# A change to a kernel

A Trainium2 kernel in raw Bass. Each change is traced through the code before it is run; then its result is given, and at the end why.

## The inputs

From the reference program:

~~~python
kernel_name = 'mk_perceiver_d2_seqx_r4_c846f5'
~~~

The reference program's inputs, by name, type and shape:

~~~text
x: float32 [4, 256, 256]
ctx_1024: float32 [4, 4096, 256]
L0_xattn_w_q: float32 [256, 256]
L0_xattn_b_q: float32 [256]
L0_xattn_w_k: float32 [256, 256]
L0_xattn_b_k: float32 [256]
L0_xattn_w_v: float32 [256, 256]
L0_xattn_b_v: float32 [256]
L0_xattn_w_o: float32 [256, 256]
L0_xattn_b_o: float32 [256]
L0_attn_Wqkv_w: float32 [768, 256]
L0_attn_Wqkv_b: float32 [768]
L0_attn_conv_w: float32 [256, 256, 3]
L0_attn_conv_b: float32 [256]
L0_attn_out_w: float32 [256, 256]
L0_attn_out_b: float32 [256]
L0_ffn_Wqkv: float32 [6, 256, 3072]
L0_ffn_q_scale: float32 [6, 64]
L0_ffn_k_scale: float32 [6, 64]
L0_ffn_Wo: float32 [6, 1024, 256]
L0_ffn_ln_g: float32 [6, 256]
L0_ffn_ln_b: float32 [6, 256]
L0_ffn_W1: float32 [6, 256, 1364]
L0_ffn_b1: float32 [6, 1364]
L0_ffn_W2: float32 [6, 682, 256]
L0_ffn_b2: float32 [6, 256]
L1_xattn_Wq: float32 [256, 256]
L1_xattn_Wk: float32 [256, 256]
L1_xattn_Wv: float32 [256, 256]
L1_xattn_Wo: float32 [256, 256]
L1_xattn_bo: float32 [256]
L1_attn_conv_w: float32 [256, 4]
L1_attn_Wq: float32 [256, 128]
L1_attn_Wkg: float32 [256, 128]
L1_attn_Wv: float32 [256, 256]
L1_attn_Wg: float32 [256, 256]
L1_attn_bg: float32 [256]
L1_attn_Wout: float32 [256, 256]
L1_attn_aug_balance: float32 [128]
L1_ffn_gate_w: float32 [64, 256]
L1_ffn_gate_bias: float32 [64]
L1_ffn_w_gate: float32 [64, 256, 128]
L1_ffn_w_up: float32 [64, 256, 128]
L1_ffn_w_down: float32 [64, 128, 256]
~~~

## The kernel

This version passes the check below. Parts that the changes do not touch are left out, as marked.

~~~python
from contextlib import ExitStack
import numpy as np
import concourse.bass as bass
from concourse import mybir
F32 = mybir.dt.float32
F32R = mybir.dt.float32r
ALU = mybir.AluOpType
ACT = mybir.ActivationFunctionType
AX = mybir.AxisListType
P = 128
B, S, D = 4, 256, 256
N = B * S
NT = N // P
KC = D // P
H = 16
SK = 4096
# ... lines 17 to 21 left out
        self.sem, self.step, self.base, self.n = sem, step, 0, 0
# ... lines 23 to 25 left out
class Waits:
    def __init__(self, engine):
        self.engine, self.passed = engine, {}
    def wait_ge(self, flow, n):
        value = flow.base + n * flow.step
        if n > 0 and self.passed.get(flow.sem.name, 0) < value:
            self.engine.wait_ge(flow.sem, value)
            self.passed[flow.sem.name] = value
class Core:
    def __init__(self, nc, ctx):
        self.nc, self.ctx, self.flows = nc, ctx, {}
    def flow(self, name, step=1):
        if name not in self.flows:
            self.flows[name] = Flow(self.ctx.enter_context(self.nc.semaphore(name)), step)
# ... lines 40 to 42 left out
    def begin(self):
        for f in self.flows.values():
# ... lines 45 to 65 left out
def even(*jobs):
    ticks = max(n for _, n, _ in jobs)
    taken = [0] * len(jobs)
    out = []
    for tick in range(ticks):
        for n, (job, steps, late) in enumerate(jobs):
            start = late * ticks
            due = steps * (tick + 1 - start) / (ticks - start)
            while taken[n] < due:
                out += next(job, ())
                taken[n] += 1
    for job, _, _ in jobs:
# ... lines 78 to 80 left out
def round_robin(*jobs):
    jobs = list(jobs)
    while jobs:
        for job in list(jobs):
            got = next(job, None)
            if got is None:
                jobs.remove(job)
# ... lines 88 to 165 left out
        super().__init__(c)
        self.out, self.stored = out, c.dma_flow("stored")
    def sp(self, sp):
        on = Waits(sp)
        sp.dma_start(self.out.rearrange("b (q p) d -> p (b q) d", p=P),
                     self.c.x[:, :, :]).then_inc(*self.stored.one())
        on.wait_ge(self.stored, 1)
PARTS = ((0, 0), (0, 1), (1, 0))
class Cross(Stage):
    KB = 1024
    CH = 512
    PC = 512
    NKB = SK // KB
    ITEMS = B * NKB
    DH = D // H
    ROWS = 3 * DH
    ALL_ROWS = ROWS + 2
    KEY_PART, QUERY_PART = (0, 1, 0), (0, 0, 1)
    KT = KB // P
    QUADS = H // 4
    SLOTS = QUADS * KT
    VW = DH + 1
    NU = 3
# ... lines 189 to 195 stand in the diff
        self.ins = dict(ctx_t=ctx_t, wq=wq, wk=wk, wv=wv, wo=wo, bq=bq, bk=bk, bv=bv, bo=bo)
        self.kscratch, self.load = kscratch, load
        KB, KT, VW, NKB, CH = self.KB, self.KT, self.VW, self.NKB, self.CH
        with ExitStack() as ctx:
            def sb(n, shape, dt=F32):
                return ctx.enter_context(nc.sbuf_tensor(f"{name}_{n}", shape, dt))
            def ps(n, shape, dt=F32):
                return ctx.enter_context(nc.psum_tensor(f"{name}_{n}", shape, dt))
            self.q_base = sb("q_base", [P, H // 2, N], F32R)
            self.wp = sb("wp", [P, 2, 2, KC, D], F32R)
            self.wq_sb, self.wo_sb = sb("wq", [P, KC, D]), sb("wo", [P, KC, D])
            self.bias_k, self.bias_q = sb("bias_k", [P, KC]), sb("bias_q", [P, 2, KC])
            self.bv_sb, self.bo_sb = sb("bv", [P, D]), sb("bo", [P, D])
            self.ks = [sb(f"ks{u}", [P, 4, KB], F32R) for u in range(self.NU)]
            self.vs = sb("vs", [P, self.NV, KT, H, VW])
            self.cx, self.cxp = sb("cx", [P, 2, KC, CH]), sb("cxp", [P, 2, 2, KC, CH], F32R)
            self.k32, self.kp = sb("k32", [P, 2, self.PC]), sb("kp", [P, 2, 2, self.PC], F32R)
            self.o_all = sb("o_all", [P, NKB, 2, H, VW])
            self.ex = sb("ex", [P, self.NE, 4, S])
            self.o_sb = sb("o_sb", [P, 2, S])
            self.att, self.at = sb("att", [P, 2, D]), sb("at", [P, KC, S])
            self.m_part = sb("m_part", [P, 2, 2, H, 2])
            self.m_blk2 = sb("m_blk", [P, 2, NKB, 2, H])
            self.m_neg, self.m_cols = sb("m_neg", [P, 2, 2, 4]), sb("m_cols", [P, 2, 2, 8])
            self.m_rows = sb("m_rows", [8, 2, S], F32R)
            self.w_blk = sb("w_blk", [P, NKB, 2, H])
            self.m_all, self.acc, self.rec = sb("m_all", [P, 2, 4]), sb("acc", [P, 2, 4, VW]), sb("rec", [P, 2, 4])
            self.xt = sb("xt", [P, KC, N])
            self.units = [ps(f"unit{i}", [P, 2, 512]) for i in range(self.UNITS)]
            self.pv, self.side = ps("pv", [P, 512]), ps("side", [P, 512])
# ... lines 226 to 232 left out
        self.w_high, self.w_low, self.bias_done = f("w_high"), f("w_low"), f("xa_bias_done")
        self.rstd_done = f("xa_rstd_done")
        self.cx_in = [d(f"in{i}") for i in range(2)]
        self.cx_high, self.cx_low = f("x_high"), f("x_low")
        self.kp_out = [d(f"out{i}") for i in range(2)]
        self.ks_in = [d(f"in{2 + i}") for i in range(self.NU)]
        self.rest_in = d("in17")
        self.q_in = [d(f"in{5 + b}") for b in range(B)]
        self.m_in = [d(f"in{9 + g}") for g in range(self.QUADS)]
        self.ones, self.ones_in = f("xa_ones"), d("small_in")
        self.normed, self.turned, self.rest = f("normed"), f("turned"), f("half")
        self.xt_dve, self.xt_act = f("xt_dve"), f("xt_act")
        self.full, self.dve_out, self.act_out = f("xa_full"), f("xa_dve_out"), f("xa_act_out")
        self.k_parts = f("xa_k_parts")
        self.sc_full, self.ex_done, self.pv_done = f("up_full"), f("l_xt"), f("down_full")
        self.o_done, self.m_best, self.m_done = f("y_out"), f("best_done"), f("placed")
        self.w_sub, self.w_exp = f("xa_w_sub"), f("xa_w_exp")
        self.o_chain, self.att_done = f("xa_o_chain"), f("l_y")
        self.var_ready, self.x_chain = f("var_ready"), f("x_chain")
        self.plan = self.steps()
        self.count_uses()
    def keys(self, i, mt):
# ... lines 255 to 265 stand in the diff
        queries = [("turn",), ("query", 0, 0), ("query", 0, 1)]
        if self.load is None:
            out = [("norm",), ("turn",), ("weights",), ("ones",), ("ctx", 0), ("ctx", 1)]
            out += queries[1:] + [("split", 0), ("split", 1)] + keys + [("stack_k", 0), ("stack_q", 0), ("rest_k",)]
        else:
            out = [("weights",), ("ctx", 0), ("load",), ("ctx", 1), ("ones",), ("split", 0), ("stats",)]
# ... lines 272 to 321 stand in the diff
    def count_uses(self):
        self.use, self.place_of, self.away, self.before, self.chunk = {}, {}, {}, {}, {}
        count = {"dve": 0, "act": 0}
        done, unit, side, early = {}, 0, 0, 0
        started = weighed = False
        self.beside, last = {}, None
        first = [("side", self.side)] + [(f"{n}", self.units[2][:, n, :]) for n in range(2)]
        for step in self.plan:
            kind = step[0]
            started = started or kind == "max"
            if kind in ("key", "query"):
                self.chunk[step] = len(self.chunk)
            if kind in ("max", "scores"):
                n = unit % self.UNITS
                names, place = [f"{2 * n - 4}", f"{2 * n - 3}"], self.units[n]
                unit += 1
            elif kind in ("key", "query") and not started:
                name, place = first[early % 3]
                names, early = [name], early + 1
            elif kind in ("key", "value", "query") and not weighed:
                names, place = (["side"], self.side) if side % 2 else (["pv"], self.pv)
                side += 1
            elif kind in ("key", "value", "query", "max_rows", "turn_out", "project_out"):
                names, place = ["side"], self.side
            elif kind == "gather":
                names, place = ["side"], self.side[:, S:2 * S]
                if last[0] == "max_rows":
                    self.beside[last] = step
            elif kind == "weigh" and not weighed:
# ... lines 351 to 354 left out
            if kind != "scores":
                engine = "dve" if kind in ("max", "project_out") else "act"
# ... lines 357 to 362 left out
            beside = kind == "gather" and last[0] == "max_rows"
# ... lines 364 to 367 left out
    def split_of(self, step):
        n, width = self.chunk[step], self.PC if step[0] == "key" else S
# ... lines 370 to 373 left out
    def last_value(self, m):
        return "value", m // 2, 2 * (m % 2) + 1
    def stack(self, sp, unit, cols, arrived):
        for j, part in enumerate(self.KEY_PART):
            for odd in range(2):
                row = 64 * odd + self.DH * j
                sp.dma_start(self.ks[unit % self.NU][row:row + self.DH, :, cols].bitcast(F32),
                             self.kscratch[unit, part, :, cols]
                             .rearrange("(h r d) n -> r d h n", r=2, d=self.DH)[odd]).then_inc(*arrived.one())
# ... lines 383 to 389 left out
    def sp(self, sp):
        x, on, c = self, Waits(sp), self.c
        ins = x.ins
        for step in x.plan:
# ... lines 394 to 416 left out
            elif kind == "ctx":
                m, = a
                i, ch = divmod(m, 2)
                b, kb = divmod(i, x.NKB)
                at = kb * x.KB + ch * x.CH
# ... lines 422 to 427 left out
            elif kind == "key" or kind == "query":
                n = x.chunk[step]
                on.wait_ge(x.k_parts, 2 * n + 2)
                if kind == "key":
                    i, mt, at = a
                    unit, width = 2 * i + mt, x.PC
                else:
                    at, mt = a
                    unit, width = 2 * x.ITEMS + mt, S
                sp.dma_start(x.kscratch[unit, :, :, at * width:(at + 1) * width].rearrange("c p n -> p c n"),
                             x.kp[:, n % 2, :, 0:width].bitcast(F32)).then_inc(*x.kp_out[n % 2].one())
            elif kind == "stack_q":
                b, = a
                for mt in range(2):
                    x.staged(on, ("query", b, mt))
                for mt in range(2):
                    for j, part in enumerate(x.QUERY_PART):
                        for odd in range(2):
                            row = 64 * odd + x.DH * j
                            sp.dma_start(x.q_base[row:row + x.DH, 4 * mt:4 * mt + 4,
                                                  b * S:(b + 1) * S].bitcast(F32),
                                         x.kscratch[2 * x.ITEMS + mt, part, :, b * S:(b + 1) * S]
                                         .rearrange("(h r d) n -> r d h n", r=2, d=x.DH)[odd]
                                         ).then_inc(*x.q_in[b].one())
            elif kind == "stack_k":
                unit, = a
                u = unit % x.NU
                if u == x.NU - 1:
                    on.wait_ge(x.ones_in, 2 * x.NU)
                if unit >= x.NU:
                    on.wait_ge(x.sc_full, 16 * (unit - x.NU) + 16)
                for j in range(x.KB // x.PC if unit else 1):
                    x.staged(on, ("key", unit // 2, unit % 2, j))
                x.stack(sp, unit, slice(0, x.KB if unit else x.CH), x.ks_in[u])
            elif kind == "rest_k":
                x.staged(on, ("key", 0, 0, 1))
                x.stack(sp, 0, slice(x.CH, x.KB), x.rest_in)
            elif kind == "max_rows":
                n, = a
                i, g = divmod(n, 4)
                b = i // x.NKB
# ... lines 469 to 471 left out
                for r in range(4):
                    odd, pair = divmod(r, 2)
                    row = 64 * odd + x.ROWS
                    sp.dma_start(x.q_base[row:row + 2, 2 * g + pair, b * S:(b + 1) * S].bitcast(F32),
                                 x.m_rows[2 * r:2 * r + 2, n % 2, :].bitcast(F32)).then_inc(*x.m_in[g].one())
    def pool(self, pool):
# ... lines 478 to 485 left out
        for step in x.plan:
            kind, *a = step
            if kind == "split":
# ... lines 489 to 498 left out
            elif kind == "key" or kind == "query":
# ... lines 500 to 506 left out
            elif kind == "place_max":
                n, = a
                i, g = divmod(n, 4)
                b, kb = divmod(i, x.NKB)
# ... lines 511 to 515 left out
                pool.tensor_scalar(neg, x.m_blk2[:, b % 2, kb, :, 4 * g:4 * g + 4], -1.0, None,
                                   ALU.mult).then_inc(*x.m_done.one())
                on.wait_ge(x.m_done, 3 * n + 1)
                if n >= 2:
                    on.wait_ge(x.full, x.use["max_rows", n - 2] + 1)
# ... lines 521 to 525 left out
    def act(self, act):
        x, on = self, Waits(act)
        DH = x.DH
        for step in x.plan:
            kind, *a = step
            if step in x.use and kind not in ("max", "project_out"):
# ... lines 532 to 535 left out
            elif kind == "split":
# ... lines 537 to 542 left out
            elif kind == "key" or kind == "query":
# ... lines 544 to 547 left out
                src = bank[:, 0:x.PC if kind == "key" else S]
                if kind == "key" and x.ins["bk"] is not None:
                    mt = a[1]
                    on.wait_ge(x.wq_in, 3)
                    act.activation(out, src, ACT.Identity,
                                   bias=x.bias_k[:, mt:mt + 1]).then_inc(*x.act_out.one())
                elif kind == "query" and x.ins["bq"] is not None:
                    mt = a[1]
                    on.wait_ge(x.bias_done, 1)
                    act.activation(out, src, ACT.Identity, bias=x.bias_q[:, 1, mt:mt + 1],
                                   scale=0.25).then_inc(*x.act_out.one())
                else:
                    act.activation(out, src, ACT.Copy,
                                   scale=0.25 if kind == "query" else 1.0).then_inc(*x.act_out.one())
            elif kind == "value":
# ... lines 563 to 569 left out
            elif kind == "max_rows":
# ... lines 571 to 575 left out
            elif kind == "scores":
# ... lines 577 to 582 left out
            elif kind == "weigh":
                n, = a
                if n % 8 == 7:
                    m = n // 8
                    on.wait_ge(x.pv_done, n + 1)
                    if m >= 2:
                        on.wait_ge(x.full, x.use["gather", m - 2] + 1)
                    act.activation(x.o_sb[:, m % 2, :], x.pv[:, 0:S], ACT.Copy).then_inc(*x.o_done.one())
            elif kind == "gather":
                m, = a
                i, g = divmod(m, 4)
                b, kb = divmod(i, x.NKB)
# ... lines 595 to 598 left out
                act.activation(x.o_all[:, kb, :, 4 * g:4 * g + 4, :],
                               bank.rearrange("p (q h v) -> p q h v", q=2, h=4)[:, :, :, 0:x.VW],
                               ACT.Copy).then_inc(*x.act_out.one())
            elif kind == "place_max":
                m, = a
                i, g = divmod(m, 4)
                b, kb = divmod(i, x.NKB)
                if kb == x.NKB - 1:
# ... lines 607 to 609 left out
            elif kind == "turn_out":
# ... lines 611 to 613 left out
    def dve(self, dve):
        x, on, c = self, Waits(dve), self.c
        DH, VW, NKB = x.DH, x.VW, x.NKB
        for step in x.plan:
# ... lines 618 to 633 left out
            elif kind == "split":
# ... lines 635 to 640 left out
            elif kind == "stack_k" and a[0] == 0:
# ... lines 642 to 648 left out
            elif kind == "max":
# ... lines 650 to 654 left out
                dve.tensor_reduce(x.m_part[:, i % 2, qt, 2 * pair:2 * pair + 2, ch:ch + 1],
                                  x.place_of[step][:, :, :], AX.X, ALU.max).then_inc(*x.dve_out.one())
            elif kind == "place_max":
                n, = a
                i, g = divmod(n, 4)
                b, kb = divmod(i, NKB)
# ... lines 661 to 665 left out
                dve.tensor_tensor(m_blk[:, kb, :, :], x.m_part[:, i % 2, :, hs, 0],
                                  x.m_part[:, i % 2, :, hs, 1], ALU.max).then_inc(*x.m_best.one())
                if kb == NKB - 1:
                    on.wait_ge(x.m_best, n + 1)
                    dve.tensor_reduce(x.m_all[:, :, :].rearrange("p q (h o) -> p q h o", o=1),
                                      m_blk.rearrange("p k q h -> p q h k"), AX.X,
                                      ALU.max).then_inc(*x.w_sub.one())
                    on.wait_ge(x.w_sub, x.w_sub.n)
                    all4 = (x.m_all[:, :, :].rearrange("p (o q) h -> p o q h", o=1)
                            .to_broadcast([P, NKB, 2, 4]))
                    dve.tensor_tensor(x.w_blk[:, :, :, hs], m_blk, all4, ALU.subtract).then_inc(*x.w_sub.one())
            elif kind == "combine":
# ... lines 678 to 680 left out
                if part == 0:
                    ob = x.o_all[:, :, :, hs, :].rearrange("p k q h v -> p (k q) h v")
                    wb = (x.w_blk[:, :, :, hs].rearrange("p k q (h o) -> p (k q) h o", o=1)
                          .to_broadcast([P, NKB * 2, 4, VW]))
                    on.wait_ge(x.w_exp, n + 1)
                    on.wait_ge(*x.away["gather", 4 * (NKB * b + NKB - 1) + g])
                    dve.tensor_tensor(ob, ob, wb, ALU.mult).then_inc(*x.o_chain.one())
                elif part == 1:
                    on.wait_ge(x.o_chain, x.o_chain.n)
                    dve.tensor_reduce(x.acc[:, :, :, :].rearrange("p q h v -> p q (h v)")
                                      .rearrange("p q (w o) -> p q w o", o=1),
                                      x.o_all[:, :, :, hs, :].rearrange("p k q h v -> p q (h v) k"), AX.X,
                                      ALU.add).then_inc(*x.o_chain.one())
                else:
# ... lines 695 to 697 left out
                    if b:
                        on.wait_ge(x.full, x.use["turn_out", b - 1] + 1)
# ... lines 700 to 712 left out
            elif kind == "project_out":
# ... lines 714 to 724 left out
    def max_of(self, t):
        i, s = divmod(t, self.SLOTS)
        return i, 2 * (s // 8) + s // 2 % 2, s % 2, s // 4 % 2
    def pe(self, pe):
        x, on, c = self, Waits(pe), self.c
        KT, NKB = x.KT, x.NKB
        for step in x.plan:
# ... lines 732 to 739 left out
            elif kind == "query":
                b, mt = a
# ... lines 742 to 744 left out
                for k in range(KC):
                    mm = pe.matmul(bank[:, 0:S], x.wq_sb[:, k, mt * P:(mt + 1) * P],
                                   x.xt[:, k, b * S:(b + 1) * S], start=(k == 0), stop=(k == KC - 1))
                mm.then_inc(*x.full.one())
            elif kind == "key":
                i, mt, j = a
# ... lines 751 to 753 left out
                for k in range(KC):
                    for wpart, xpart in PARTS:
                        mm = pe.matmul(bank[:, :], x.wp[:, 0, wpart, k, mt * P:(mt + 1) * P],
# ... lines 757 to 759 left out
            elif kind == "value":
# ... lines 761 to 773 left out
            elif kind == "scores":
                n, = a
                quad, kt = divmod(n, KT)
                i, g = divmod(quad, 4)
                b, unit = i // NKB, quad // 2
                on.wait_ge(x.m_in[g], 4 * (i + 1))
                on.wait_ge(x.ones_in, 2 * x.NU)
                for pair in range(2):
                    for odd in range(2):
                        rows = slice(64 * odd, 64 * odd + x.ALL_ROWS)
                        mm = pe.matmul(bank[:, odd, pair * S:pair * S + S],
                                       x.ks[unit % x.NU][rows, 2 * (g % 2) + pair, kt * P:(kt + 1) * P],
                                       x.q_base[rows, 2 * g + pair, b * S:(b + 1) * S], start=True, stop=True)
                mm.then_inc(*x.sc_full.one())
            elif kind == "max":
                t, = a
                i, pair, qt, ch = x.max_of(t)
                b, unit = i // NKB, 2 * i + pair // 4
# ... lines 792 to 794 left out
                on.wait_ge(x.ks_in[unit % x.NU], 6 * (unit // x.NU + 1))
                if ch:
                    on.wait_ge(x.rest_in, 6)
                for odd in range(2):
                    rows = slice(64 * odd, 64 * odd + x.ROWS)
                    mm = pe.matmul(bank[:, odd, :],
                                   x.q_base[rows, pair, b * S + qt * P:b * S + (qt + 1) * P],
                                   x.ks[unit % x.NU][rows, pair % 4, ch * 512:(ch + 1) * 512],
                                   start=True, stop=True)
                mm.then_inc(*x.full.one())
            elif kind == "weigh":
                n, = a
                quad, kt = divmod(n, KT)
                i, g = divmod(quad, 4)
                on.wait_ge(x.ex_done, n + 1)
                on.wait_ge(*x.away["value", i, kt // 2])
                if kt == 0:
                    on.wait_ge(x.o_done, quad)
                for j in range(4):
                    mm = pe.matmul(x.pv[32 * j:32 * j + x.VW, 0:S], x.vs[:, i % x.NV, kt, 4 * g + j, :],
                                   x.ex[:, n % x.NE, 2 * (j % 2) + j // 2, :], start=(kt == 0),
                                   stop=(kt == KT - 1))
                mm.then_inc(*x.pv_done.one())
            elif kind == "gather":
# ... lines 819 to 824 left out
            elif kind == "max_rows":
# ... lines 826 to 830 left out
            elif kind == "turn_out":
# ... lines 832 to 841 left out
            elif kind == "project_out":
                b, = a
                on.wait_ge(*x.away["turn_out", b])
# ... lines 845 to 853 left out
class Attention:
    LAG = 3
    def __init__(self, c, name, ctx, banks, n_pt, at_once, rounds, skip):
# ... lines 857 to 859 left out
        self.keys, self.first, self.off = (P, 2 * P - skip), (0, skip), (0, P)
        self.place = (0, P + skip)
        self.width, self.n_pt, self.step = sum(self.keys), n_pt, P // at_once
        self.p = ctx.enter_context(nc.sbuf_tensor(f"{name}_p", [P, 5, 3 * P], F32))
        self.pt = ctx.enter_context(nc.sbuf_tensor(f"{name}_pt", [P, n_pt, 3 * P], F32))
        self.stat = ctx.enter_context(nc.sbuf_tensor(f"{name}_stat", [P, 5, 4, 2], F32))
# ... lines 866 to 870 left out
    def steps(self, n0, heads):
        full = []
        for i in range(len(heads) + self.LAG + 1):
            out = []
            if i < len(heads):
                out.append(("front", n0 + i, *heads[i]))
            if 0 <= i - 1 < len(heads):
                out.append(("divide", n0 + i - 1, *heads[i - 1]))
            if 0 <= i - self.LAG < len(heads):
                if len(full) == self.at_once + 1:
                    out.append(("apply", full[0][0], full[0][1], tuple(h for _, _, h in full[:-1])))
                    full = full[-1:]
                n = n0 + i - self.LAG
                full.append((n, *heads[i - self.LAG]))
                out.append(("turn", n, *heads[i - self.LAG]))
            if i == len(heads) + self.LAG:
                out.append(("apply", full[0][0], full[0][1], tuple(h for _, _, h in full)))
            yield out
    def pe_step(self, pe, on, st, step):
        kind, n, b, h = step
        NS = len(self.s_banks)
        if kind == "front":
            s = self.s_banks[n % NS]
            on.wait_ge(self.low_done, 2 * (n - NS) + 2)
            for q in range(2):
                mm = pe.matmul(s[:, self.off[q]:self.off[q] + self.keys[q]], st.q_of(b, h, q),
                               st.k_of(b, h, self.first[q], self.keys[q]), start=True, stop=True)
# ... lines 898 to 906 left out
        elif kind == "apply":
# ... lines 908 to 912 left out
            for first, cols, keys, kt in ((True, slice(0, 2 * P), slice(0, 2 * P), 0),
                                          (False, slice(P, 2 * P), slice(2 * P, 3 * P), 1)):
                for j, head in enumerate(heads):
                    mm = pe.matmul(self.o_bank[self.step * j:self.step * j + self.step, cols],
                                   st.v_of(b, kt, head), self.pt[:, (n + j) % self.n_pt, keys],
                                   start=first and round_ == 0,
                                   stop=not first and round_ == self.rounds - 1)
            mm.then_inc(*self.pv_done.one())
    def dve_step(self, dve, on, st, step):
        kind, n, b, h = step
        t3 = self.stat[:, n % 5, :, :]
        if kind == "front":
# ... lines 925 to 927 left out
            for q in range(2):
                at = slice(self.off[q], self.off[q] + self.keys[q])
                to = slice(self.place[q], self.place[q] + self.keys[q])
# ... lines 931 to 940 left out
        kind, n, b, h = step
# ... lines 942 to 946 left out
    def act_step(self, act, on, st, step):
        kind, n, b, h = step
        t3 = self.stat[:, n % 5, :, :]
        if kind == "front":
            for q in range(2):
                low = self.p[:, n % 5, self.place[q]:self.place[q] + self.keys[q]]
# ... lines 953 to 966 left out
class Conv(Stage):
    GH = 8
    G = H // GH
    STRIPS = 4
    SW = P // STRIPS
    DH = D // H
    def __init__(self, c, g, places, results):
# ... lines 974 to 976 left out
        GH, G, SW = self.GH, self.G, self.SW
        with ExitStack() as ctx:
            def sb(n, shape, dt=F32):
                return ctx.enter_context(nc.sbuf_tensor(f"ca_{n}", shape, dt))
            self.wq, self.wk, self.wo = (sb(n, [P, KC, D]) for n in ("wq", "wk", "wo"))
            self.wv = sb("wv", [P, KC, H * SW])
            self.cw = sb("cw", [P, 3, G, D])
            self.cols, self.own = sb("cols", [P, 5, G]), sb("own", [P, 2])
# ... lines 985 to 987 left out
            self.q, self.k = sb("q", [P, GH, G, N]), sb("k", [P, G, N])
            self.v = sb("v", [P, NT, H * SW])
            self.cc = sb("cc", [P, G, B, S + 2])
            self.banks = [ctx.enter_context(nc.psum_tensor(f"ca_bank{i}", [P, 512], F32)) for i in range(8)]
            bk = self.banks
            self.at = Attention(c, "ca", ctx, ((bk[0], bk[1], bk[4]), (bk[2], bk[3]), bk[5]), 6,
# ... lines 994 to 1005 left out
        self.steps = [sum(self.at.steps(n0, heads), []) for n0 in (0, len(heads))]
    def projections(self):
        out = []
        for gr in range(self.G):
# ... lines 1010 to 1013 left out
        for n, (kind, a) in enumerate(out):
# ... lines 1015 to 1022 left out
    def k_of(self, b, h, first, n):
        return self.k[:, h // self.GH, b * S + first:b * S + first + n]
# ... lines 1025 to 1046 left out
    def pool(self, pool):
# ... lines 1048 to 1055 left out
        for steps in self.steps:
            for step in steps:
# ... lines 1058 to 1071 left out
    def act(self, act):
        on = Waits(act)
        for first, last in ((2, 4), (4, 8)):
            zeros = (self.c.ident[:, :].rearrange("p (o n) -> p o n", o=1)
                     .to_broadcast([P, (last - first) * self.G * N // P, P]))
            act.activation(self.q[:, first:last, :, :].rearrange("p h g (a n) -> p (h g a) n", n=P), zeros,
                           ACT.Copy, scale=0.0).then_inc(*self.zero_act.one())
            if first == 2:
# ... lines 1080 to 1083 left out
        for kind, a, n, bank, _, _ in self.projections():
# ... lines 1085 to 1091 left out
        for step in self.steps[0]:
            self.at.act_step(act, on, self, step)
        for gr in range(self.G):
# ... lines 1095 to 1100 left out
        for step in self.steps[1]:
            self.at.act_step(act, on, self, step)
    def dve(self, dve):
# ... lines 1104 to 1107 left out
        for kind, a, n, bank, _, _ in self.projections():
# ... lines 1109 to 1131 left out
        for step in self.steps[0]:
            self.at.dve_step(dve, on, self, step)
        for gr in range(self.G):
# ... lines 1135 to 1140 left out
        for step in self.steps[1]:
# ... lines 1142 to 1150 left out
    def pe(self, pe):
# ... lines 1152 to 1155 left out
        for kind, a, n, bank, _, _ in uses:
# ... lines 1157 to 1176 left out
        for step in self.steps[0]:
            self.at.pe_step(pe, on, self, step)
        on.wait_ge(self.at.o_out, self.G * B)
        on.wait_ge(self.cw_in, 1)
        on.wait_ge(self.zero_pool, 2)
        for gr in range(self.G):
            for b in range(B):
# ... lines 1184 to 1186 left out
                for i in range(3 * self.G):
                    t, kk = divmod(i, self.G)
                    mm = pe.matmul(self.banks[6 + b % 2][:, 0:S], self.cw[:, t, kk, gr * P:(gr + 1) * P],
                                   self.cc[:, kk, b, t:t + S], start=(i == 0), stop=(i == 3 * self.G - 1))
                mm.then_inc(*self.cv_full.one())
        on.wait_ge(self.cv_dve, 4 * self.G * B)
        on.wait_ge(self.cv_act, 4 * self.G * B)
        for step in self.steps[1]:
            self.at.pe_step(pe, on, self, step)
        on.wait_ge(self.at.o_out, 2 * self.G * B)
        for t in range(NT):
            b, qt = divmod(t, 2)
            on.wait_ge(self.added, t - 1)
            for kk in range(self.G):
                mm = pe.matmul(self.banks[6 + t % 2][:, 0:D], self.cc[:, kk, b, 1 + qt * P:1 + (qt + 1) * P],
                               self.wo[:, kk, :], start=(kk == 0), stop=(kk == self.G - 1))
# ... lines 1203 to 1206 left out
DEPTH = 6
# ... lines 1208 to 1213 left out
class Local(Stage):
# ... lines 1215 to 1217 left out
    LOADS = ((9.54, "load_part", 3, (0, 0)), (8.35, "load_part", 3, (0, 1)), (16.83, "load_part", 3, (1, 0)),
             (20.12, "load_part", 3, (1, 1)), (35.06, "load_part", 3, (2, 0)), (36.37, "load_part", 3, (2, 1)),
             (5.97, "load_scl", 3, ()), (16.81, "tables", 3, ()), (99.77, "load_b2", 3, ()),
             (15.94, "split", 3, (0, 0)), (15.86, "split", 3, (0, 1)), (20.73, "split", 3, (1, 0)),
             (20.85, "split", 3, (1, 1)), (39.64, "split", 3, (2, 0)), (40.07, "split", 3, (2, 1)),
             (68.64, "load_back", 3, (0,)), (75.9, "load_back", 3, (1,)), (78.58, "load_back", 3, (2,)))
    TABLE = ((-5.23, "proj", 0, 0, 0), (-4.15, "proj", 0, 0, 1), (-2.06, "sumsq", 0, 0, 0),
# ... lines 1225 to 1230 left out
             (15.38, "sumsq", 1, 1, 1), (16.6, "turn", 1, 0, 1), (18.26, "values", 0, 0),
             (18.32, "norm", 1, 1), (21.3, "scale_k", 1), (22.64, "turn", 1, 1, 0), (23.23, "turn", 1, 1, 1),
             (23.33, "values", 1, 0), (39.24, "values", 0, 1), (40.17, "values", 1, 1), (56.63, "wo", 0),
# ... lines 1234 to 1237 left out
    def __init__(self, c, g):
        super().__init__(c)
        nc, self.g, HP = c.nc, g, self.HP
        with ExitStack() as ctx:
            def sb(n, shape, dt=F32):
                return ctx.enter_context(nc.sbuf_tensor(f"lt_{n}", shape, dt))
# ... lines 1244 to 1260 left out
            self.banks = [ctx.enter_context(nc.psum_tensor(f"lt_bank{i}", [P, 512], F32)) for i in range(8)]
            self.at = Attention(c, "lt", ctx, (self.banks[0:2], self.banks[2:4], self.banks[4]), 4, 2, 1, WINDOW)
# ... lines 1263 to 1282 left out
        kinds = ("features", "proj", "turn", "values", "wo", "roll", "ft", "w1", "w2")
        banked = [s for s in self.plan if s[0] in kinds]
        self.use = {s: n for n, s in enumerate(banked)}
        for j in range(2, DEPTH * B):
            assert self.use["features", *divmod(j, B)] > self.use["values", *divmod(j - 2, B), 1, 1]
        self.split = {s[1:]: n + 1 for n, s in enumerate(s for s in self.plan if s[0] == "split")}
        self.idle, self.splits, self.vacant = {}, {}, {}
        after, loads, splits, held = (self.gen_full, 0), 0, 0, [0, 0]
        for s in self.plan:
            if s[0] == "load_part":
                self.idle[s], loads = after, loads + 1
                self.vacant[s], held[s[3]] = held[s[3]], self.split[s[1:]]
            elif s[0] == "split":
                splits += 1
            elif s[0] == "gate":
                assert loads == splits
# ... lines 1299 to 1303 left out
    def order(self):
        put = self.plan.append
# ... lines 1306 to 1310 left out
        put(("split", 0, 0, 0))
# ... lines 1312 to 1314 left out
        put(("split", 0, 0, 1))
# ... lines 1316 to 1325 left out
        jobs = [(l, b) for l in range(DEPTH) for b in range(B)]
        timed = []
        for j, (l, b) in enumerate(jobs):
            for tick, kind, *a in self.TABLE:
                if kind == "fs" and j + 1 == len(jobs):
                    tick, kind = self.ROLL, "roll"
                timed.append((self.TICKS * j + tick, len(timed), (kind, l, b, *a)))
            if l + 1 < DEPTH:
                for tick, kind, when, a in self.LOADS:
                    if b == when:
                        timed.append((self.TICKS * j + tick, len(timed), (kind, l + 1, *a)))
            if j + 1 < len(jobs):
                l2, b2 = divmod(j + 1, B)
                timed.append((self.TICKS * j + self.FEATURES, len(timed), ("features", l2, b2)))
                timed.append((self.TICKS * j + self.LOW, len(timed), ("x_low", l2, b2)))
        for n, half in enumerate(self.FIRST):
            timed.append((half, len(timed), ("split", 0, 1 + n // 2, n % 2)))
        end = self.TICKS * (len(jobs) - 1)
# ... lines 1344 to 1377 left out
        for step in self.plan:
# ... lines 1379 to 1440 left out
        for step in self.plan:
# ... lines 1442 to 1479 left out
        for step in self.plan:
# ... lines 1481 to 1543 left out
    def dve(self, dve):
# ... lines 1545 to 1552 left out
        for step in self.plan:
# ... lines 1554 to 1564 left out
            elif kind == "split":
                l, sec, half = a
                at = slice(half * 512, half * 512 + 512)
                for k, raw in enumerate(self.raw(half)):
                    on.wait_ge(self.w_high, KC * self.split[l, sec, half] - KC + k + 1)
# ... lines 1570 to 1601 left out
            elif kind == "sumsq":
# ... lines 1603 to 1609 left out
                dve.tensor_reduce(self.nrm[:, pn % 2, 0, half * 8:half * 8 + 8],
                                  self.t_sq[:, (2 * pn + half) % 2, :].rearrange("p (h d) -> p h d", d=LH),
                                  AX.X, ALU.add).then_inc(*self.sum_done.one())
# ... lines 1613 to 1734 left out
    def pe(self, pe):
        c, on = self.c, Waits(pe)
        for step in self.plan:
# ... lines 1738 to 1751 left out
            elif kind == "proj":
                tile, sec, half = a[2:]
                on.wait_ge(*self.freed(("features", l, b)))
                on.wait_ge(self.w_low, self.split[l, sec, half])
# ... lines 1756 to 1768 left out
            elif kind == "values":
                tile, half = a[2:]
                on.wait_ge(*self.freed(("features", l, b)))
                on.wait_ge(self.w_low, self.split[l, 2, half])
                self.by_parts(pe, bank, par, tile, 2, half).then_inc(*self.gen_full.one())
            elif kind == "attend":
# ... lines 1775 to 1784 left out
                if what == "apply" and n % (H // 2) == 0:
                    for tile in range(2):
                        on.wait_ge(*self.freed(("values", *divmod(j, B), tile, 2 * (n % H) // H)))
# ... lines 1788 to 1838 left out
class Gated(Stage):
    GROUPS = ((0, 1), (2, 3))
    def __init__(self, c, g):
        super().__init__(c)
        nc, self.g = c.nc, g
        with ExitStack() as ctx:
            def sb(n, shape, dt=F32):
                return ctx.enter_context(nc.sbuf_tensor(f"gla_{n}", shape, dt))
# ... lines 1847 to 1906 left out
    def act(self, act):
        on = Waits(act)
        def steps(x, s, n=1):
# ... lines 1910 to 1914 left out
        for n, (first, last) in enumerate(self.GROUPS):
# ... lines 1916 to 1928 left out
        for s in range(B):
            on.wait_ge(self.pool_done, 2 * s + 1)
            act.activation(steps(self.own, s), steps(self.own, s), ACT.Sigmoid).then_inc(*self.own_done.one())
        for s in range(B):
            on.wait_ge(self.g_out, s + 1)
            act.activation(steps(self.gt, s), steps(self.gt, s), ACT.Silu).then_inc(*self.g_done.one())
        def square(s):
            on.wait_ge(self.centred, s + 1)
            act.activation(steps(self.sq, s), steps(self.o, s), ACT.Square).then_inc(*self.squared.one())
# ... lines 1938 to 1954 left out
    def dve(self, dve):
# ... lines 1956 to 1960 left out
        def steps(x, s, n=1):
# ... lines 1962 to 1979 left out
        def log_gate(n):
            first, last = self.GROUPS[n]
# ... lines 1982 to 1985 left out
        def keys(s):
            on.wait_ge(self.gate_act, 3 * (s // 2) + 3)
            dve.tensor_scalar(steps(kk, s), steps(eg, s), -1.0, 1.0, ALU.mult, ALU.add).then_inc(*chain.one())
            linked()
            on.wait_ge(self.qk_out, 4 * s + 4)
            dve.tensor_tensor(steps(t2, s), steps(q, s), steps(kk, s), ALU.mult).then_inc(*chain.one())
            augb = self.aug[:, :].rearrange("p (o n) -> p o n", o=1).to_broadcast([P, 2, P])
            linked()
            dve.tensor_tensor(steps(t1, s), steps(t2, s), augb, ALU.mult).then_inc(*chain.one())
            linked()
            dve.tensor_reduce(per_head(self.c_own, s, 1), in_heads(steps(t1, s), DK), AX.X,
                              ALU.add).then_inc(*self.coef.one())
            dve.tensor_reduce(per_head(self.c_last, s, 1), in_heads(steps(t2, s), DK), AX.X,
                              ALU.add).then_inc(*self.coef.one())
            on.wait_ge(self.coef, 2 * s + 2)
# ... lines 2001 to 2014 left out
        def centre(s):
# ... lines 2016 to 2021 left out
            dve.tensor_reduce(stats(self.mu, s), oh, AX.X, ALU.add).then_inc(*chain.one())
# ... lines 2023 to 2150 left out
EXPERTS, GROUPS, TOP_GROUPS, TOP = 64, 8, 4, 8
# ... lines 2152 to 2157 left out
DENSE, LAST = 17, 3
LATER = EXPERTS - DENSE
# ... lines 2160 to 2162 left out
class Experts(Stage):
    AHEAD = 6
# ... lines 2165 to 2170 left out
    def __init__(self, c, g, places, results, out):
# ... lines 2172 to 2174 left out
        with ExitStack() as ctx:
            def sb(n, shape, dt=F32):
                return ctx.enter_context(nc.sbuf_tensor(f"moe_{n}", shape, dt))
# ... lines 2178 to 2230 left out
        first = ((("up", u),) for u in range(self.AHEAD))
# ... lines 2232 to 2241 left out
        for step in later:
# ... lines 2243 to 2256 left out
        for n, step in enumerate(downs):
# ... lines 2258 to 2365 left out
    def higher(self, act, on, n):
        s = n % (self.AHEAD + 1)
        on.wait_ge(self.h_done, n + 1)
        on.wait_ge(self.y_full, 2 * (n - self.AHEAD - 1) + 2)
# ... lines 2370 to 2478 left out
    def add(self, dve, on, t):
        if t in self.ADDED_BY_PE:
            on.wait_ge(self.pe_summed, self.ADDED_BY_PE.index(t) + 1)
            total = self.sum_bank(t)
        else:
            total = self.sum[:, t % 2, :]
# ... lines 2485 to 2490 left out
        dve.tensor_tensor(self.c.x[:, t, :], self.c.x[:, t, :], total, ALU.add).then_inc(*self.added.one())
# ... lines 2492 to 2570 left out
    def route(self, dve, on, r):
        chain = self.chain
        two = slice(2 * r, 2 * r + 2)
        value = self.val[:, two, DENSE:].rearrange("p t (o e) -> p t o e", o=1).to_broadcast([P, 2, 8, LATER])
# ... lines 2575 to 2580 left out
        for t in range(2):
            top = dve.max(self.at8[:, t, :], self.val[:, 2 * r + t, DENSE:])
        top.then_inc(*chain.one())
# ... lines 2584 to 2588 left out
        dve.tensor_tensor(self.own[:, :, :, :], value, best, ALU.is_equal).then_inc(*chain.one())
# ... lines 2590 to 2697 left out
def scratch_tensors(nc):
    return {"keys": nc.dram_tensor("keys", (2 * B * (SK // 1024) + 2, 2, P, 1024), F32, kind="Internal").ap(),
            "parked": nc.dram_tensor("parked", (P, NT, D), F32, kind="Internal").ap(),
            "places": nc.dram_tensor("places", (PLACES, ROW), F32, kind="Internal").ap(),
            "results": nc.dram_tensor("results", (8 * N, D), F32, kind="Internal").ap()}
# ... lines 2703 to 2712 left out
def more_layout(a, o, rows, cols):
# ... lines 2714 to 2776 left out
    token = np.arange(NT)[None, :, None] * P + np.arange(P)[:, None, None]
# ... lines 2778 to 2780 left out
def build(nc, ins, out, scratch, first=0, last=5):
# ... lines 2782 to 2785 left out
        c.parked = scratch["parked"]
# ... lines 2787 to 2839 left out
~~~

## The check

Each version is built for the chip and then run in the instruction-level simulator with its race detector on. The run must end, and the outputs must be finite and agree with the reference within bounds. A version can fail by a data race, a semaphore race, a deadlock, NaN or inf, wrong values, a read of memory that it has not written, or a refusal by the build. The simulator fills memory that was never written with NaN and refuses most reads of bytes that still belong to an earlier tile.

## Change 1, to the kernel above

~~~diff
--- before.py
+++ after.py
@@ -189,7 +189,9 @@
     NV = 2
     UNITS = 3
     NE = 4
-    LEAD = 18
+    LEAD, ROWS_AT = 18, 11
+    EARLY = True
+    ORDER = ("M S M W W X S M G S M C W W S M S J M C S M J S S M C W W W W").split()
     def __init__(self, c, name, ctx_t, wq, wk, wv, wo, bq, bk, bv, bo, kscratch, load=None):
         super().__init__(c)
         nc = c.nc
@@ -255,11 +257,18 @@
         return [("key", i, mt, j) for j in range(self.KB // self.PC)]
     def filling(self):
         values = lambda i: [("value", i, t) for t in range(self.KT // 2)]
-        queries = lambda b: [("query", b, mt) for mt in range(2)]
-        first = values(0)
-        out = self.keys(0, 1) + first[0:2] + queries(1) + first[2:4] + queries(2) + queries(3)
+        out = [] if self.EARLY else self.keys(0, 1) + values(0)
         for i in range(1, self.ITEMS):
             out += self.keys(i, 0) + self.keys(i, 1) + values(i)
+        return out
+    def follow(self, step):
+        out = [step]
+        if step[0] == "value" and step[2] % 2 == 1:
+            m = 2 * (step[1] + 1) + step[2] // 2
+            out += [("split", m)] if m < 2 * self.ITEMS else []
+            out += [("ctx", m + 2)] if m + 2 < 2 * self.ITEMS else []
+        if step[0] == "query" and step[2] == 1:
+            out.append(("stack_q", step[1]))
         return out
     def steps(self):
         keys = self.keys(0, 0)
@@ -272,50 +281,58 @@
             out += keys[0:1] + [("split", 1), ("norm",)] + keys[1:2]
             out += queries[0:1] + [("stack_k", 0)] + queries[1:] + [("stack_q", 0), ("rest_k",)]
         out += [("ctx", 2), ("ctx", 3), ("late",)]
-        total = self.SLOTS * self.ITEMS
-        batch = self.SLOTS * self.NKB
+        for step in self.keys(0, 1) + [("value", 0, t) for t in range(self.KT // 2)]:
+            out += self.follow(step)
+            if step == ("key", 0, 1, 1):
+                out.append(("stack_k", 1))
+        total, quads = self.SLOTS * self.ITEMS, 4 * self.ITEMS
+        per_batch = 4 * self.NKB
         jobs = self.filling()
-        outputs = [(batch * (b + 1) + at, (kind, b)) for b in range(B)
-                   for at, kind in ((18, "turn_out"), (22, "project_out"))]
-        for t in range(-self.LEAD, total + 24, 2):
-            top = t + self.LEAD
-            quad, at = divmod(t, 8)
-            side = []
-            if at == 0 and 0 <= quad + 1 < 4 * self.ITEMS:
-                side.append(("max_rows", quad + 1))
-            if at == 0 and 0 <= quad - 2 < 4 * self.ITEMS:
-                side.append(("gather", quad - 2))
-            if not side and outputs and outputs[0][0] <= t:
-                side.append(outputs.pop(0)[1])
-            while len(side) < (2 if t < 0 else 1) and jobs and self.may_fill(jobs[0], t):
-                side.append(jobs.pop(0))
-            for odd in range(2):
-                if 0 <= t + odd < total:
-                    out.append(("scores", t + odd))
-                if top < total:
-                    out.append(("max", top + odd))
-                if odd == 0:
-                    out += [("weigh", n) for n in (t - 2, t - 1) if 0 <= n < total]
-            if top < total and top % 8 == 6:
-                out.append(("place_max", top // 8))
-            for step in side:
-                out.append(step)
-                if step[0] == "value" and step[2] % 2 == 1:
-                    m = 2 * (step[1] + 1) + step[2] // 2
-                    out += [("split", m)] if m < 2 * self.ITEMS else []
-                    out += [("ctx", m + 2)] if m + 2 < 2 * self.ITEMS else []
-                if step[0] == "query" and step[2] == 1:
-                    out.append(("stack_q", step[1]))
-            unit, at_u = divmod(t + 32, 16)
-            if at_u == 0 and 2 <= unit < 2 * self.ITEMS:
-                out.append(("stack_k", unit))
-            if t == 2 - self.LEAD:
-                out.append(("stack_k", 1))
-            if quad >= 2 and at >= 2:
-                b, kb = divmod((quad - 2) // 4, self.NKB)
-                if kb == self.NKB - 1 and b < B:
-                    out.append(("combine", b, (quad - 2) % 4, at // 2 - 1))
-        assert not jobs and not outputs
+        extra = {}
+        for b in range(B):
+            extra[per_batch * (b + 1) + 2], extra[per_batch * (b + 1) + 3] = ("turn_out", b), ("project_out", b)
+            if b + 1 < B:
+                extra[per_batch * b + 5], extra[per_batch * b + 7] = ("query", b + 1, 0), ("query", b + 1, 1)
+        top = 0
+        def maximum():
+            steps = [("max", top)]
+            return steps + [("place_max", top // 8)] if top % 8 == 7 else steps
+        while top < self.LEAD:
+            out += maximum()
+            top += 1
+            if top == self.ROWS_AT:
+                out.append(("max_rows", 0))
+        for quad in range(quads + 4):
+            scores, weighs, parts = 8 * quad, 8 * quad - 2, 0
+            b, kb = divmod((quad - 2) // 4, self.NKB)
+            summing = quad >= 2 and kb == self.NKB - 1 and b < B
+            for token in self.ORDER:
+                if token == "M" and top < total:
+                    out += maximum()
+                    top += 1
+                elif token == "S":
+                    if scores < total:
+                        out.append(("scores", scores))
+                    scores += 1
+                elif token == "W":
+                    if 0 <= weighs < total:
+                        out.append(("weigh", weighs))
+                    weighs += 1
+                elif token == "G":
+                    if quad + 1 < quads:
+                        out.append(("max_rows", quad + 1))
+                    if 0 <= quad - 2 < quads:
+                        out.append(("gather", quad - 2))
+                    if quad % 2 == 0 and quad // 2 + 2 < 2 * self.ITEMS:
+                        out.append(("stack_k", quad // 2 + 2))
+                elif token == "J" and jobs and self.may_fill(jobs[0], scores):
+                    out += self.follow(jobs.pop(0))
+                elif token == "X" and quad in extra:
+                    out += self.follow(extra.pop(quad))
+                elif token == "C" and summing:
+                    out.append(("combine", b, (quad - 2) % 4, parts))
+                    parts += 1
+        assert not jobs and not extra and top == total
         return out
     def may_fill(self, job, t):
         return job[0] != "value" or t > self.SLOTS * (job[1] - self.NV + 1)
~~~

### Trace

1. The diff in order:
   - The constants add `ROWS_AT = 11`, `EARLY = True` and a token list `ORDER`.
   - `filling()` drops the item 0 jobs and the queries.
   - A new `follow()` appends `split`, `ctx` and `stack_q` after a job.
   - `steps()` emits keys(0,1) and values(0) before the first `max`. It then runs a lead of 18 maxes and 68 quads of tokens. The steps `max_rows`, `gather`, `stack_k`, `query`, `turn_out`, `project_out` and `combine` move.
   - No buffer, bank, semaphore or shape is redefined. Only the plan order that every engine walks changes.

2. Constants: `KT` = 1024/128 = 8, `QUADS` = 4, `SLOTS` = 32, `ITEMS` = 4·4 = 16. So `total` = 512, `quads` = 64 and `per_batch` = 16. Counting tokens in `ORDER`: M is at places 1, 3, 8, 11, 16, 19, 22, 26, which is eight. S is at 2, 7, 10, 15, 17, 21, 24, 25, also eight. W is at 4, 5, 13, 14, 28 to 31, eight again. C is at 12, 20, 27; X is at 6, G at 9, J at 18 and 23.

3. Does the closing `assert not jobs and not extra and top == total` hold? `filling()` with `EARLY` gives 15 items of 4 keys and 4 values, 120 jobs. Two J per quad use them up in quads 0 to 59 if `may_fill` never refuses. A value of item i falls in quads 4(i-1)+2 and +3, where `scores` exceeds 32(i-1), so it does not refuse. The keys of `extra` are 18, 19, 34, 35, 50, 51, 66, 67 and 5, 7, 21, 23, 37, 39, all below 68. `top` is 18 + 8q and reaches 512 in quad 61. The assert passes. `maximum()` only reads `top` from the enclosing scope, so that is legal Python too.

4. Lead: does `max_rows` come after its `place_max`? `place_max 0` follows max 7, and `("max_rows", 0)` follows the eleventh max. In quad q, M lifts `top` from 18+8q, so max 8(q+2)+7 is the sixth M, and `place_max q+2` comes there. `max_rows q+1` at G in quad q needs `place_max q+1`, emitted in quad q-1 (or in the lead, for q = 0). `place_max n` waits for `x.use["max_rows", n - 2] + 1`, whose step stands in quad n-3. The order is consistent.

5. Combine and outputs: for b = 0 the summing quads are 14 to 17. In quad 14, gather 12 is emitted at G (place 9) and the first C is at place 12, so `x.away["gather", ...]` is behind it. `turn_out` at quad 18 and `project_out` at 19 follow the last C of quad 17. No backward wait appears among the printed lines.

6. Values and `vs`: `NV` = 2, so value(i) overwrites item i-2. At the first J of quad 4(i-1), the W tokens at places 4, 5, 13, 14 have emitted weighs up to 8q+1, past 32(i-1)-1. Value steps thus stand behind the last weigh of the old item. The evacuating wait is in a line left out.

7. Queries: `follow` places `stack_q b` directly behind `("query", b, 1)`. The pair for b = 1 is at quads 5 and 7, and max of batch 1 starts at t = 128. `top` is 18+8·13 = 122 at quad 13. That is ample.

8. Key staging: does each `stack_k` stand behind the key steps it needs? Unit 1 does: it is emitted after `("key", 0, 1, 1)`. For later units the lines are `if quad % 2 == 0 and quad // 2 + 2 < 2 * self.ITEMS: out.append(("stack_k", quad // 2 + 2))`, run at G, place 9 of the quad. Quad 0 therefore emits `("stack_k", 2)` at place 9. Unit 2 is item 1, mt 0, whose chunks are `("key", 1, 0, 0)` and `("key", 1, 0, 1)`. Those are the first two entries of `jobs`, emitted by J at places 18 and 23 of quad 0. Nothing earlier in the plan emits them, because the steps before the loop end with values(0) and the lead holds only maxes, `place_max` and `max_rows`.

9. What does SP do with that order? For `stack_k` it runs `for j in range(x.KB // x.PC if unit else 1): x.staged(on, ("key", unit // 2, unit % 2, j))`, that is, for keys (1,0,0) and (1,0,1). The increments that show staging are `.then_inc(*x.kp_out[n % 2].one())`, on the DMA that SP itself starts in the `key` branch. Chunks before the loop are key(0,0) twice, query 0 twice and key(0,1) twice, so 0 to 5. The two keys are chunks 6 and 7. Chunk 6 is the fourth DMA on `kp_out[0]`; chunks 0, 2 and 4 give three. SP stands at `stack_k 2` waiting for a fourth completion, while the instruction that starts it is later on the same SP stream.

10. Could `staged` be something other than a wait on `kp_out`? Its body is left out. It takes `on` and a key or query step, and its calls stand just before DMAs that read `kscratch`. The Trainium skill's DMA page says a DMA that reads what an earlier DMA wrote needs the issuing engine to wait on the first one's completion semaphore, so this is its purpose. Another engine cannot supply the write, since only SP's branch writes `x.kscratch` in the printed lines.

11. Was this order safe before? The removed loop filled two jobs per step at t < 0, from -18. That is about 17 jobs, beyond the 12 for item 0 and the queries, so keys (1,0,0) and (1,0,1) were in the plan before `stack_k 2` at t = 0, which also came after the side jobs. The removed lead filling was what kept keys ahead of the stack.

12. Later units: quad 2's `stack_k 3` needs key(1,1,*), emitted in quad 1, which is fine. Quad 4's `stack_k 4` needs key(2,0,*), which come from J in quad 4, later again. The inversion repeats for every even unit, so it is no edge effect. Downstream, PE reaches max 64//2 = 32 in quad 1 and waits for `x.ks_in[unit % x.NU]` with unit 2, which never arrives, so every engine stops.

13. Weighing: the circular wait in steps 8 and 9 is on a single in-order queue, certain on every schedule and early in the stage. The plan itself builds, and no printed line gives an earlier race or a wrong value. The forecast is a hang, with SP held at `stack_k 2`; the only reserve is the unseen body of `staged`.

Verdict before the run: it deadlocks (chance of passing: 4 in 100).

### Result

The version deadlocked.

~~~text
DeadlockException: Deadlock detected!
simulate(): machine quiescent with 55 timeline(s) still parked — deadlock:
  core 0 I-1016: parked on SemWait { wait: SyncWait { sync_type: semaphore, id: 116, ant_name: Some("out0"), wait_mode: sem_ge_imm, wait_value: Some(64), wait_reg: None }, receive_overhead_ns: 35 }
  core 0 I-139: parked on SemWait { wait: SyncWait { sync_type: semaphore, id: 116, ant_name: Some("out0"), wait_mode: sem_ge_imm, wait_value: Some(64), wait_reg: None }, receive_overhead_ns: 0 }
  core 0 I-1968: parked on SemWait { wait: SyncWait { sync_type: semaphore, id: 136, ant_name: Some("xa_full"), wait_mode: sem_ge_imm, wait_value: Some(50), wait_reg: None }, receive_overhead_ns: 4 }
  core 0 I-4139: parked on SemWait { wait: SyncWait { sync_type: semaphore, id: 136, ant_name: Some("xa_full"), wait_mode: sem_ge_imm, wait_value: Some(49), wait_reg: None }, receive_overhead_ns: 7 }
[cut]
~~~

## Trying a fix

Steps 8 and 9 found this: the wait for 64 on `out0` is chunk 6's completion, the fourth of 16. The wait for 49 on `xa_full` fits max 32, held for unit 2. The message is cut. The repair must put each `stack_k` behind both J tokens.

~~~diff
--- before.py
+++ after.py
@@ -324,6 +324,4 @@
                     if 0 <= quad - 2 < quads:
                         out.append(("gather", quad - 2))
-                    if quad % 2 == 0 and quad // 2 + 2 < 2 * self.ITEMS:
-                        out.append(("stack_k", quad // 2 + 2))
                 elif token == "J" and jobs and self.may_fill(jobs[0], scores):
                     out += self.follow(jobs.pop(0))
@@ -333,4 +331,6 @@
                     out.append(("combine", b, (quad - 2) % 4, parts))
                     parts += 1
+            if quad % 2 == 0 and quad // 2 + 2 < 2 * self.ITEMS:
+                out.append(("stack_k", quad // 2 + 2))
         assert not jobs and not extra and top == total
         return out
~~~

At the end of quad 2u-4 both keys of an even unit u stand in the plan, and an odd unit's keys came a quad earlier. The wait on `sc_full` for 16u-32 counts only scores of earlier quads. Max 16u is the seventh M of quad 2u-3, so it follows the stack. The counts of DMAs stay. The remaining risk is a second fault past quad 1, which the hang hid, in waits that are left out. Chance of passing: 86 in 100.

The patched version passed the check.

The run confirms that a `stack_k` behind both J tokens ends the hang; the patched version was not run on a chip. This cures the fault. The cause's "must put each `stack_k` behind both J tokens" is too wide: an odd unit has its keys one quad before its `stack_k`, so only even units needed the move. Given up is the earlier place of an odd unit's `stack_k` at token G, which was sound. Moving both J tokens before G in `ORDER` might also serve.

## Why change 1 failed

SP walks the plan in order, so a DMA that a `stack_k` waits for has to stand earlier in the plan. The rule comes from the code's order and the message. The removed loop's jobs at t < 0 kept it before. A chip would hang too: the Trainium skill's DMA page puts semaphore waits on the issuing sequencer, so SP could not reach the later DMA.

The trace in hindsight. The forecast was right. Step 9 decided it, on the inversion found in step 8. One number is false, in step 11: "about 17 jobs". The old loop had 17 slots at t < 0, but after 12 jobs and the four keys of item 1 came `("value", 1, 0)`, which `may_fill` refuses until t > 0. So 16 jobs were placed; the protection that the step describes still stands.

Step 10 inferred the left-out body of `staged`; the result settles that a wait on `out0` for 64 is reached and never met. Step 6 left an evacuating wait open in unseen lines. The patched version passed with the value steps in the same quads, so no fault showed there or at any later place that the hang had hidden.

To carry over. When a static plan walked by every engine is reordered, check for each step that waits on a DMA whether the step issuing that DMA on the same queue stands earlier in the new plan, at the first trip and where the filling jobs have lost their head start.
